# A change to a kernel

A Trainium2 kernel in Tile for eight cores. Each change is traced through the code before it is run; then its result is given, and at the end why.

## The reference

~~~python
import numpy as np
import jax
import jax.numpy as jnp
def _softmax(x, axis=-1):
    return jax.nn.softmax(x, axis=axis)
def _gelu(x):
    return jax.nn.gelu(x, approximate=True)
def _silu(x):
    return jax.nn.silu(x)
def _sigmoid(x):
    return jax.nn.sigmoid(x)
def _layernorm(x, axis=-1, eps=1e-5):
    m = jnp.mean(x, axis=axis, keepdims=True)
    v = jnp.var(x, axis=axis, keepdims=True)
    return (x - m) / jnp.sqrt(v + eps)
def _scatter_add(tgt, idx, src, axis=0):
    return tgt.at[idx].add(src)
def _segment_sum(src, seg, n):
    return jax.ops.segment_sum(src, seg, n)
kernel_name = 'mk_conv_preact_d1_conv_nchw128_9bf02f'
def setup_float32(seed: int = 0):
    np.random.seed(seed)
    _w = jnp.asarray
    def _rec_inputs():
        import jax
        import jax.numpy as jnp
        _gk = jax.random.key(0)
        x = -0.000296 + 1 * jax.random.normal(jax.random.fold_in(_gk, 1), (160, 128, 32, 32), jnp.float32)
        return x
    x = _rec_inputs()
    def _L0_conv_setup():
        import jax, jax.numpy as jnp
        import numpy as np
        N = 5
        IN_CH = 128
        OUT_CH = 128
        K = 3
        STRIDE = 1
        PAD = 1
        RES_DENOS = (3.0, 5.0)
        def _ste_floor(v):
            return v + jax.lax.stop_gradient(jnp.floor(v) - v)
        key = jax.random.key(0)
        kx, ku = jax.random.split(key)
        D = IN_CH * OUT_CH * K * K
        x = jax.random.normal(kx, (160, IN_CH, 32, 32), dtype=jnp.float32)
        U = jax.random.normal(ku, (N, D), dtype=jnp.float32) * jnp.sqrt(2.0 / D).astype(jnp.float32)
        return {'x': x, 'U': U}
    _L0_conv_all = _L0_conv_setup()
    _L0_conv_in = {k: v for k, v in _L0_conv_all.items() if k in ('U', )}
    del _L0_conv_all
    return {
        "x": x,
        "L0_conv_U": _L0_conv_in["U"],
    }
def reference_float32(x, L0_conv_U):
    import jax
    import jax.numpy as jnp
    def _L0_conv_ref(x, U):
        import jax, jax.numpy as jnp
        import numpy as np
        N = 5
        IN_CH = 128
        OUT_CH = 128
        K = 3
        STRIDE = 1
        PAD = 1
        RES_DENOS = (3.0, 5.0)
        def _ste_floor(v):
            return v + jax.lax.stop_gradient(jnp.floor(v) - v)
        beta = jnp.max(U)
        alpha = jnp.min(U)
        s1 = (beta - alpha) / RES_DENOS[0]
        v1 = s1 * _ste_floor(U / s1)
        s2 = s1 / RES_DENOS[1]
        v2 = s2 * _ste_floor((U - v1) / s2)
        w = (v1 + v2).reshape(OUT_CH * N, IN_CH, K, K)
        B, C, H, W = x.shape
        xb = x.reshape(B // N, N * C, H, W)
        act = jax.lax.conv_general_dilated(xb, w, window_strides=(STRIDE, STRIDE), padding=[(PAD, PAD), (PAD, PAD)], dimension_numbers=('NCHW', 'OIHW', 'NCHW'), feature_group_count=N)
        b2, c2, h2, w2 = act.shape
        return act.reshape(b2 * N, c2 // N, h2, w2)
    def _gn(v, G=32, eps=1e-5):
        B_, C_, H_, W_ = v.shape
        g = v.reshape(B_, G, C_ // G, H_, W_)
        m = jnp.mean(g, axis=(2, 3, 4), keepdims=True)
        s = jnp.var(g, axis=(2, 3, 4), keepdims=True)
        return ((g - m) / jnp.sqrt(s + eps)).reshape(v.shape)
    def _ln_c(v, eps=1e-6):
        m = jnp.mean(v, axis=1, keepdims=True)
        s = jnp.var(v, axis=1, keepdims=True)
        return (v - m) / jnp.sqrt(s + eps)
    def _ln_t(v, eps=1e-5):
        m = jnp.mean(v, axis=-1, keepdims=True)
        s = jnp.var(v, axis=-1, keepdims=True)
        return (v - m) / jnp.sqrt(s + eps)
    def _to_tokens(v):
        B_, C_, H_, W_ = v.shape
        return v.reshape(B_, C_, H_ * W_).transpose(0, 2, 1)
    def _from_tokens(t, like):
        B_, C_, H_, W_ = like.shape
        return t.transpose(0, 2, 1).reshape(B_, C_, H_, W_)
    x = x + _L0_conv_ref(_gn(x), L0_conv_U)
    return x
def setup_inputs():
    return {k: jnp.asarray(v).astype(jnp.bfloat16) for k, v in setup_float32(0).items()}
def reference(**inputs):
    out = reference_float32(**{k: v.astype(jnp.float32) for k, v in inputs.items()})
    return jax.tree.map(lambda v: v.astype(jnp.bfloat16), out)
~~~

## The kernel

This version passes the check below.

~~~python
import concourse.bass as bass
import concourse.tile as tile
from concourse import mybir
from concourse.libnrt import get_dma_mask_from_physical, logical_to_physical_core_id, PhysicalAddress
from concourse.masks import make_identity
BF = mybir.dt.bfloat16
F32 = mybir.dt.float32
ET = mybir.EngineType
ALU = mybir.AluOpType
ACTF = mybir.ActivationFunctionType
AX = mybir.AxisListType
N_ARMS = 256
COUNTS = (4, 4, 5, 5, 6)
BANK = 2
SLOTS = 3
MAGIC = 1.5 * 2.0**23
AHEAD = 6
def input_shard_spec():
    return {}
POS = [(s, p) for s in range(5) for p in range(COUNTS[s])]
FIRST = [sum(COUNTS[:s]) for s in range(5)]
N_POS = len(POS)
ALL, MOST = tuple(range(1, 8)), tuple(range(2, 8))
MAKERS = (
    [ALL] * 4,
    [ALL] * 4,
    [ALL] * 3 + [MOST, MOST[:5]],
    [ALL] * 2 + [MOST] * 3,
    [MOST] * 5 + [MOST[:2]],
)
def image_of(rank, j):
    s, p = POS[j]
    makers = MAKERS[s]
    if rank == 0:
        q = sum(map(len, makers)) + p
    elif rank in makers[p]:
        q = sum(map(len, makers[:p])) + makers[p].index(rank)
    else:
        return None
    return 5 * q + s if q < 32 else None
OWN = sum(image_of(0, j) is not None for j in range(N_POS))
MSGS = [(j, h, 2 * j + h) for j in range(4) for h in range(2)]
MSGS += [(j, None, (1, 2, 4, 6, 3, 0)[j % 6]) for j in range(4, N_POS)]
SINGLES = 20
GROUPS = (((1,), (2, 4), (5, 6), (3,), (7,)), ((1, 2), (4,), (5, 6), (3, 7)), ((1, 2), (4, 5, 6), (3, 7)))
def groups_of(m):
    return GROUPS[min(m, len(GROUPS) - 1)]
SEMS = {}
for _m, (_, _, _k) in enumerate(MSGS):
    for _g in range(len(groups_of(_m))):
        SEMS.setdefault((_k, _g), len(SEMS))
N_ARRIVED = len(SEMS)
def sem_of(r, m):
    (g,) = [i for i, rs in enumerate(groups_of(m)) if r in rs]
    return SEMS[MSGS[m][2], g]
def kernel(tc, ins, outs):
    nc = tc.nc
    x_d = ins["x"].rearrange("b c h w -> c b (h w)")
    u_d = ins["L0_conv_U"].rearrange("n (o k) -> n o k", o=128)
    u_flat = ins["L0_conv_U"].rearrange("n k -> (n k)")
    out_d = outs[0].rearrange("b c h w -> c b (h w)")
    share = 5 * 128 * 1152 // 8
    with (
        tc.sbuf_pool(name="keep", bufs=1) as keep,
        tc.sbuf_pool(name="work", bufs=3) as work,
        tc.psum_pool(name="ps_t", bufs=3) as ps_t,
        tc.psum_pool(name="ps_c", bufs=4) as ps_c,
        tc.psum_pool(name="ps_s", bufs=1) as ps_s,
        tc.manual_schedule(engines={ET.PE, ET.Activation, ET.DVE, ET.SP, ET.Pool}),
    ):
        recv = keep.tile([128, 7, SLOTS * BANK * 1024], BF, name="recv")
        every = keep.tile([2, 8, 1], F32, name="every")
        xt = [keep.tile([128, 2048], BF, name=f"x_{i}") for i in range((N_POS + 1) // 2)]
        def part(t, j, h=None):
            at = 1024 * (j % 2)
            return t[:, at : at + 1024] if h is None else t[:, at + 512 * h : at + 512 * h + 512]
        def xs(j, h=None):
            return part(xt[j // 2], j, h)
        ut = [keep.tile([128, 1152], BF, name=f"u_{s}") for s in range(5)]
        wt = [keep.tile([128, 9, 128], BF, name=f"w_{s}") for s in range(5)]
        xp = [keep.tile([128, 34, 34], BF, name=f"xp_{i}") for i in range(4)]
        piece = keep.tile([128, share // 128], BF, name="piece")
        with tc.collective(
            replica_groups=[list(range(8))],
            shared_outs=[recv[:], every[:]],
            sems=N_ARRIVED + SLOTS + 1,
        ) as cc:
            arrived = lambda r, m: cc.sems[sem_of(r, m)]
            ack = cc.sems[N_ARRIVED : N_ARRIVED + SLOTS]
            every_sem = cc.sems[N_ARRIVED + SLOTS]
            def load(items, ranged=False, eng=nc.sync, ranks=range(8)):
                for arm in tc.SwitchCoreId([eng.engine], n=N_ARMS):
                    r = arm.logical % 8
                    if r not in ranks:
                        continue
                    if ranged:
                        mine = u_flat[r * share : (r + 1) * share].rearrange("(p f) -> p f", p=128)
                        nc.sync.dma_start(out=piece[:], in_=mine)
                    for it in items:
                        if isinstance(it, tuple):
                            if any(image_of(r, j) is not None for j in range(N_POS) if POS[j][0] == it[1]):
                                eng.dma_start(out=ut[it[1]][:], in_=u_d[it[1]])
                        elif image_of(r, it) is not None and (r > 1 or it not in (6, 7) or eng is nc.gpsimd):
                            eng.dma_start(out=xs(it), in_=x_d[:, image_of(r, it), :])
            def target(it):
                return ut[it[1]][:] if isinstance(it, tuple) else xs(it)
            def gate(it):
                if it in scarce:
                    nc.vector.memset(target(it).bitcast(F32), 0.0)
                else:
                    nc.vector.memset(target(it)[:, :2], 0.0)
            load([0], ranged=True)
            nc.sync.dma_start(out=ut[0][:], in_=u_d[0])
            load([1])
            nc.sync.dma_start(out=ut[1][:], in_=u_d[1])
            warm = keep.tile([128, 512], BF, name="warm")
            nc.vector.memset(warm[:], 0.0)
            ones2 = keep.tile([2, 128], BF, name="ones2")
            nc.vector.memset(ones2[:], 1.0)
            half = keep.tile([128, 1], F32, name="half")
            nc.vector.memset(half[:], -0.5 + 2.0**-20)
            eps = keep.tile([128, 1], F32, name="eps")
            nc.vector.memset(eps[:], 1e-5)
            less_eps = keep.tile([128, 1], F32, name="less_eps")
            nc.vector.memset(less_eps[:], -1e-5)
            gmask = keep.tile([128, 128], F32, name="gmask")
            nc.vector.memset(gmask[:], 0.25)
            for t in xp:
                nc.vector.memset(t[:, 0:34:33, :], 0.0)
                nc.vector.memset(t[:, :, 0:34:33], 0.0)
            ident = keep.tile([128, 128], BF, name="ident")
            make_identity(nc, ident[:])
            ident15 = keep.tile([128, 128], BF, name="ident15")
            nc.vector.tensor_scalar(out=ident15[:], in0=ident[:], scalar1=15.0, scalar2=None, op0=ALU.mult)
            g3 = gmask[:].rearrange("p (g k) -> p g k", k=4)
            nc.gpsimd.affine_select(
                out=g3, in_=g3, pattern=[[-4, 32], [0, 4]], compare_op=ALU.is_ge,
                fill=0.0, base=0, channel_multiplier=1,
            )
            nc.gpsimd.affine_select(
                out=g3, in_=g3, pattern=[[4, 32], [0, 4]], compare_op=ALU.is_ge,
                fill=0.0, base=3, channel_multiplier=-1,
            )
            gmean = keep.tile([128, 128], BF, name="gmean")
            nc.gpsimd.tensor_scalar(
                out=gmean[:], in0=gmask[:], scalar1=1.0 / 1024, scalar2=0.0, op0=ALU.mult, op1=ALU.add
            )
            nc.gpsimd.memset(ut[2][:].bitcast(F32), 0.0)
            root = keep.tile([128, 1], F32, name="root")
            nc.scalar.activation(out=root[:], in_=eps[:], func=ACTF.Sqrt)
            def warm_up(n):
                for _ in range(n):
                    pd = ps_c.tile([128, 512], F32, name="ps")
                    nc.tensor.matmul(pd[:], lhsT=warm[:, :128], rhs=warm[:], start=True, stop=True)
            u3 = [u[:].rearrange("p (i t) -> p i t", t=9) for u in ut]
            turned, scaled = {}, {}
            def w_turn(s, a, b, pool=ps_t, name="pw"):
                pw = pool.tile([128, 3, 128], F32, name=name)
                for t in range(a, b):
                    nc.tensor.matmul(pw[:, t - a, :], lhsT=u3[s][:, :, t], rhs=ident15[:], start=True, stop=True)
                    turned[s, t] = pw[:, t - a : b - a, :]
            def w_scale(s, a, b, on_dve=False):
                pool, name = (work, "tf") if s else (keep, f"tf0_{a}")
                tf = pool.tile([128, b - a, 128], F32, name=name)
                src = turned[s, a][:, : b - a, :]
                if on_dve:
                    nc.vector.tensor_scalar(
                        out=tf[:], in0=src, scalar1=inv[:], scalar2=half[:], op0=ALU.mult, op1=ALU.add
                    )
                else:
                    nc.scalar.activation(out=tf[:], in_=src, func=ACTF.Identity, bias=half[:], scale=inv[:])
                scaled[s, a] = tf
            def w_round(s, a, b):
                first = max(k for t, k in scaled if t == s and k <= a)
                tf = scaled[s, first]
                nc.vector.tensor_scalar(
                    out=wt[s][:, a:b, :], in0=tf[:, a - first : b - first, :], scalar1=MAGIC, scalar2=-MAGIC, op0=ALU.add, op1=ALU.add
                )
            stats = {}
            def bn(j, h):
                if h == 0:
                    stats[j] = work.tile([128, 2, 6], F32, name="st")
                nc.vector.bn_stats(out=stats[j][:, h, :], in_=xs(j, h))
            def moments(j, mv, i):
                nc.vector.bn_aggr(out=mv[:, i, :], in_=stats[j][:])
                nc.vector.scalar_tensor_tensor(
                    out=mv[:, i, 1:2], in0=mv[:, i, 0:1], scalar=mv[:, i, 0:1], in1=mv[:, i, 1:2],
                    op0=ALU.mult, op1=ALU.add,
                )
            def spread(mv, n):
                pg = ps_s.tile([128, n, 2], F32, name="pt")
                nc.tensor.matmul(pg[:], lhsT=gmask[:], rhs=mv[:], start=True, stop=True)
                return pg
            junk = keep.tile([128, 1024], BF, name="junk")
            def sums(src, mv, i):
                n = src.shape[1]
                for k, func, scale in ((0, ACTF.Identity, 1.0 / 1024), (1, ACTF.Square, 1.0 / 32)):
                    nc.scalar.activation(
                        out=junk[:, :n], in_=src, func=func, scale=scale, accum_out=mv[:, i, k : k + 1]
                    )
            def group_mean(pg, n):
                gm = work.tile([128, n, 2], F32, name="gm")
                nc.vector.tensor_copy(out=gm[:], in_=pg[:])
                return gm
            def deviation(gm, n):
                var = work.tile([128, n], F32, name="var")
                for i in range(n):
                    nc.vector.scalar_tensor_tensor(
                        out=var[:, i : i + 1], in0=gm[:, i, 0:1], scalar=gm[:, i, 0:1], in1=gm[:, i, 1:2],
                        op0=ALU.mult, op1=ALU.subtract,
                    )
                nc.vector.tensor_scalar(
                    out=var[:], in0=var[:], scalar1=0.0, scalar2=-1.0, op0=ALU.min, op1=ALU.mult
                )
                std = work.tile([128, n], F32, name="std")
                nc.scalar.activation(out=std[:], in_=var[:], func=ACTF.Sqrt, bias=eps[:])
                return gm, std
            def scale_bias(gm, std, n):
                rstd = work.tile([128, n], F32, name="rstd")
                nc.vector.reciprocal(out=rstd[:], in_=std[:])
                nb = work.tile([128, n], F32, name="nb")
                nc.vector.scalar_tensor_tensor(
                    out=nb[:], in0=gm[:, :, 0], scalar=-1.0, in1=rstd[:], op0=ALU.mult, op1=ALU.mult
                )
                return [(rstd[:, i : i + 1], nb[:, i : i + 1]) for i in range(n)]
            def normalise(j, ab):
                nc.scalar.activation(
                    out=xp[j % len(xp)][:, 1:33, 1:33], in_=xs(j).rearrange("p (h w) -> p h w", w=32),
                    func=ACTF.Identity, bias=ab[1], scale=ab[0],
                )
            warm_up(6)
            mm = keep.tile([128, 2], BF, name="mm")
            folds = [[keep.tile([128, n], BF, name=f"fold_{i}_{n}") for n in (360, 180)] for i in range(2)]
            for i, op in enumerate((ALU.max, ALU.min)):
                nc.vector.tensor_tensor(out=folds[i][0][:], in0=piece[:, :360], in1=piece[:, 360:], op=op)
            for i, op in enumerate((ALU.max, ALU.min)):
                wide, narrow = folds[i]
                nc.vector.tensor_tensor(out=narrow[:], in0=wide[:, :180], in1=wide[:, 180:], op=op)
            for i, op in enumerate((ALU.max, ALU.min)):
                nc.vector.tensor_reduce(out=mm[:, i : i + 1], in_=folds[i][1][:], axis=AX.X, op=op, negate=i == 1)
            nc.gpsimd.tensor_copy(out=xs(2)[:, :1], in_=mm[:, 1:2])
            def fold(pm, j, ks):
                for k in ks:
                    nc.tensor.matmul(
                        pm[:], lhsT=gmean[:], rhs=xs(j)[:, 128 * k : 128 * k + 128], start=k == 0, stop=k == 7
                    )
            folded = keep.tile([128, 512], BF, name="folded")
            def squares(src, name):
                e2 = keep.tile([128, 1], F32, name=name)
                n = src.shape[1]
                nc.scalar.activation(out=junk[:, :n], in_=src, func=ACTF.Square, scale=1.0 / 32, accum_out=e2[:])
                return e2
            def spread_to(pg, e2s):
                for i, e2 in enumerate(e2s):
                    nc.tensor.matmul(pg[:], lhsT=gmask[:], rhs=e2[:], start=i == 0, stop=i == len(e2s) - 1)
            def column(name):
                return keep.tile([128, 1], F32, name=name)
            def mean_of(pm, name):
                mean, msq = column(name), column(name + "_sq")
                nc.vector.tensor_reduce(out=mean[:], in_=pm[:], axis=AX.X, op=ALU.add)
                nc.vector.scalar_tensor_tensor(
                    out=msq[:], in0=mean[:], scalar=mean[:], in1=eps[:], op0=ALU.mult, op1=ALU.subtract
                )
                return mean, msq
            def std_of(pg, msq, name):
                var, std = column(name + "_var"), column(name)
                nc.vector.scalar_tensor_tensor(
                    out=var[:], in0=pg[:], scalar=msq[:], in1=eps[:], op0=ALU.subtract, op1=ALU.max
                )
                nc.scalar.activation(out=std[:], in_=var[:], func=ACTF.Sqrt)
                return std
            def rows(j, a, b):
                return (
                    xp[j % len(xp)][:, 1 + a : 1 + b, 1:33],
                    xs(j)[:, 32 * a : 32 * b].rearrange("p (h w) -> p h w", w=32),
                )
            def act_rows(j, a, b, scale, bias):
                dst, src = rows(j, a, b)
                nc.scalar.activation(out=dst, in_=src, func=ACTF.Identity, bias=bias, scale=scale)
            e0 = squares(xs(0), "e0")
            pm0 = ps_c.tile([128, 128], F32, name="ps")
            fold(pm0, 0, range(5))
            pt = ps_c.tile([2, 128], F32, name="ps")
            nc.tensor.matmul(pt[:], lhsT=mm[:], rhs=ident[:], start=True, stop=True)
            fold(pm0, 0, range(5, 8))
            rm = keep.tile([2, 1], F32, name="rm")
            nc.vector.tensor_reduce(out=rm[:], in_=pt[:], axis=AX.X, op=ALU.max)
            cc.remote_dma_broadcast_einops(every[:], rm[:], remote_sem=every_sem, repeat="R p f -> S p R f")
            cc.wait_inc(every_sem, 16, acquire=[every[:]])
            scarce = [j for j in range(N_POS) if any(image_of(r, j) is None for r in range(8))] + [("u", 3), ("u", 4)]
            def clear(n):
                for _ in range(n):
                    nc.gpsimd.memset(target(scarce.pop(0)).bitcast(F32), 0.0)
            load(range(2, 4))
            load([4, 5], eng=nc.gpsimd)
            load([6, 7], eng=nc.gpsimd, ranks=[0, 1])
            pg0 = ps_s.tile([128, 1], F32, name="pt")
            spread_to(pg0, [e0])
            for a, b in ((0, 3), (3, 6), (6, 8)):
                w_turn(0, a, b)
            w_turn(0, 8, 9, ps_c, "ps")
            e1 = [squares(xs(1, 0), "e1_0")]
            mean0, msq0 = mean_of(pm0, "mean0")
            top = keep.tile([2, 1], BF, name="top")
            nc.vector.tensor_reduce(out=top[:], in_=every[:].rearrange("p r f -> p (r f)"), axis=AX.X, op=ALU.max)
            std0 = std_of(pg0, msq0, "std0")
            pr = ps_c.tile([128, 1], F32, name="ps")
            nc.tensor.matmul(pr[:], lhsT=ones2[:], rhs=top[:], start=True, stop=True)
            pm1 = ps_c.tile([128, 128], F32, name="ps")
            fold(pm1, 1, range(8))
            pg1 = ps_s.tile([128, 1], F32, name="pt")
            nc.tensor.matmul(pg1[:], lhsT=gmask[:], rhs=e1[0][:], start=True, stop=False)
            inv = column("inv")
            nc.vector.reciprocal(out=inv[:], in_=pr[:])
            rstd0 = column("rstd0")
            nc.vector.reciprocal(out=rstd0[:], in_=std0[:])
            w_scale(0, 0, 3)
            w_scale(0, 3, 6)
            w_scale(0, 6, 8)
            def dve_rows(a, b):
                dst, src = rows(0, a, b)
                nc.vector.tensor_scalar(
                    out=dst, in0=src, scalar1=mean0[:], scalar2=rstd0[:], op0=ALU.subtract, op1=ALU.mult
                )
            w_scale(0, 8, 9, on_dve=True)
            dve_rows(0, 13)
            w_round(0, 0, 1)
            w_round(0, 1, 3)
            nb0 = column("nb0")
            nc.vector.scalar_tensor_tensor(
                out=nb0[:], in0=mean0[:], scalar=-1.0, in1=rstd0[:], op0=ALU.mult, op1=ALU.mult
            )
            w_round(0, 3, 4)
            w_round(0, 4, 6)
            w_round(0, 8, 9)
            w_round(0, 6, 8)
            act_rows(0, 13, 17, rstd0[:], nb0[:])
            act_rows(0, 17, 32, rstd0[:], nb0[:])
            mean1, msq1 = column("mean1"), column("msq1")
            nc.scalar.activation(out=junk[:, :128], in_=pm1[:], func=ACTF.Identity, accum_out=mean1[:])
            nc.scalar.activation(
                out=msq1[:], in_=mean1[:], func=ACTF.Identity, bias=less_eps[:], scale=mean1[:]
            )
            e1.append(column("e1_1"))
            nc.vector.tensor_tensor_reduce(
                out=folded[:], in0=xs(1, 1), in1=xs(1, 1), scale=1.0 / 1024, scalar=0.0,
                op0=ALU.mult, op1=ALU.add, accum_out=e1[1][:],
            )
            s2 = column("s2")
            nc.vector.tensor_scalar(out=s2[:], in0=pr[:], scalar1=1.0 / 15.0, scalar2=None, op0=ALU.mult)
            clear(4)
            box = {}
            norm = {}
            before = [[] for _ in range(2 * N_POS)]
            amid = [[] for _ in range(2 * N_POS)]
            after = [[] for _ in range(2 * N_POS)]
            def at(where, k, f, *a, **kw):
                where[k].append(lambda: f(*a, **kw))
            def measure(js, halves=1):
                mv = box[js[0]] = work.tile([128, len(js), 2], F32, name="mv")
                for h in range(halves):
                    bn(js[0], h)
                if len(js) > 1:
                    sums(xs(js[1]), mv, 1)
            def conclude(js, halves=1):
                for h in range(halves, 2):
                    bn(js[0], h)
                moments(js[0], box[js[0]], 0)
            def finish(js):
                box[js[0]] = deviation(group_mean(spread(box[js[0]], len(js)), len(js)), len(js))
            def settle(js):
                for j, ab in zip(js, scale_bias(*box[js[0]], len(js))):
                    norm[j] = ab
            def norm_late(j):
                normalise(j, norm[j])
            def measure_act(j):
                box[j] = work.tile([128, 1, 2], F32, name="mv")
                sums(xs(j), box[j], 0)
            def settle_1():
                nc.tensor.matmul(pg1[:], lhsT=gmask[:], rhs=e1[1][:], start=False, stop=True)
                std1 = std_of(pg1, msq1, "std1")
                rstd1, nb1 = column("rstd1"), column("nb1")
                nc.vector.reciprocal(out=rstd1[:], in_=std1[:])
                nc.vector.scalar_tensor_tensor(
                    out=nb1[:], in0=mean1[:], scalar=-1.0, in1=rstd1[:], op0=ALU.mult, op1=ALU.mult
                )
                act_rows(1, 0, 17, rstd1[:], nb1[:])
                act_rows(1, 17, 32, rstd1[:], nb1[:])
            at(before, 1, settle_1)
            at(before, 1, measure, [2], 2)
            at(after, 1, conclude, [2], 2)
            at(before, 1, measure_act, 3)
            for j in (2, 3):
                at(amid, j, finish, [j])
                at(before, j + 1, settle, [j])
                at(before, j + 1, norm_late, j)
            for j in range(4, N_POS, 2):
                js = [i for i in (j, j + 1) if i < N_POS]
                at(before, 2 * j - 5, measure, js)
                at(after, 2 * j - 5, conclude, js)
                at(amid, 2 * j - 3, finish, js)
                at(before, 2 * j - 2, settle, js)
                at(before, 2 * j - 2, norm_late, j)
                if len(js) > 1:
                    at(before, 2 * j - 1, norm_late, j + 1)
            for s in range(1, 5):
                for c in range(3):
                    k = 2 * FIRST[s] - 6 + c
                    at(before, k, w_turn, s, 3 * c, 3 * c + 3)
                    at(before, k, w_scale, s, 3 * c, 3 * c + 3)
                    at(before, k + 1, w_round, s, 3 * c, 3 * c + 3)
            early, late = [("u", 2), 6, 8, 7, 9, 10, 11, 12], [13, ("u", 3), 14, 15, 16, 17, 18, ("u", 4), 19, 20, 21, 22, 23]
            for k, it in ((0, ("u", 2)), (1, 8), (2, 9), (3, 10), (4, 11), (5, 12)):
                at(after, k, gate, it)
            at(before, 6, load, early)
            for i, it in enumerate(late):
                at(after, 5 + i, gate, it)
            at(before, 18, load, late)
            def parts_of(j, h):
                return [(0, 12), (12, 16)] if j == h == 0 else [(0, 16)]
            def sent(r, j, h):
                if h is None:
                    return [(0, 32)]
                return parts_of(j, h) if r == 1 else [(0, 16)]
            for j in range(N_POS):
                s, _ = POS[j]
                pad = xp[j % len(xp)]
                for h in range(2):
                    for f in before[2 * j + h]:
                        f()
                    for a, b in parts_of(j, h):
                        ps = ps_c.tile([128, 512], F32, name="ps")[:, : 32 * (b - a)]
                        grid = ps.rearrange("p (h w) -> p h w", w=32)
                        top, end = 16 * h + a, 16 * h + b
                        whole = j == h == 0
                        for i, t in enumerate((0, 1, 2, 3, 4, 5, 8, 6, 7) if whole else (4, 0, 1, 2, 3, 5, 6, 7, 8)):
                            if i == 5 and a == 0:
                                for f in amid[2 * j + h]:
                                    f()
                            dy, dx = divmod(t, 3)
                            y0, y1, x0, x1 = top, end, 0, 32
                            if not whole or i:
                                y0, y1 = max(top, 1 - dy), min(end, 33 - dy)
                                x0, x1 = max(0, 1 - dx), min(32, 33 - dx)
                            nc.tensor.matmul(
                                grid[:, y0 - top : y1 - top, x0:x1], lhsT=wt[s][:, t, :],
                                rhs=pad[:, y0 + dy : y1 + dy, x0 + dx : x1 + dx],
                                start=i == 0, stop=i == 8,
                            )
                        x = xs(j, h)[:, 32 * a : 32 * b]
                        nc.vector.scalar_tensor_tensor(
                            out=x, in0=ps, scalar=s2[:], in1=x, op0=ALU.mult, op1=ALU.add
                        )
                    for f in after[2 * j + h]:
                        f()
            def columns(at, h):
                return slice(at, at + 1024) if h is None else slice(at + 512 * h, at + 512 * h + 512)
            def spot(j):
                return (bank(j) % SLOTS * BANK + j % BANK) * 1024
            def step(v):
                return v[1] - v[0] if len(v) > 1 else 1
            def bank(j):
                return j // BANK
            for arm in tc.SwitchCoreId([ET.Pool, ET.SP], n=N_ARMS):
                me = arm.logical % 8
                chip = arm.logical - me
                phys = lambda rank: PhysicalAddress.from_phys(
                    logical_to_physical_core_id(chip + rank, arm.node_id_4), node_id=arm.node_id_4
                )
                if me:
                    to = phys(0)
                    mask = get_dma_mask_from_physical(arm.pa.phys, to.phys)
                    owned = SLOTS - 2
                    for m, (j, h, _) in enumerate(MSGS):
                        if image_of(me, j) is None:
                            continue
                        if bank(j) > owned:
                            owned = max(bank(j), SLOTS)
                            cc.wait_inc(ack[owned % SLOTS], 1, block_collective=True)
                        there, here = columns(spot(j), h).start, columns(1024 * (j % 2), h).start
                        for a, b in sent(me, j, h):
                            cc.remote_dma(
                                recv[:, me - 1, there + 32 * a : there + 32 * b], xt[j // 2][:, here + 32 * a : here + 32 * b],
                                remote_sem=arrived(me, m), pid=to.pnc, routing_id=to.rid, dma_engine_mask=mask,
                            )
                else:
                    cc.wait_entry_barrier(synchronizes=[recv[:]])
                    def rows_of(h):
                        return slice(0, 1024) if h is None else slice(512 * h, 512 * h + 512)
                    def own(m):
                        j, h, _ = MSGS[m]
                        if image_of(0, j) is not None:
                            nc.sync.dma_start(out=out_d[:, image_of(0, j), rows_of(h)], in_=xs(j, h))
                    own(0)
                    for m, (j, h, _) in enumerate(MSGS):
                        rows = rows_of(h)
                        for g in groups_of(m):
                            if g is groups_of(m)[-1] and m + 1 < len(MSGS):
                                own(m + 1)
                            rs = [r for r in g if image_of(r, j) is not None]
                            if rs:
                                cols = columns(spot(j), h)
                                count = sum(
                                    get_dma_mask_from_physical(phys(r).phys, arm.pa.phys).bit_count()
                                    * len(sent(r, j, h))
                                    for r in rs
                                )
                                cc.wait_inc(
                                    arrived(rs[0], m), count, acquire=[recv[:, r - 1, cols] for r in rs]
                                )
                                for part_ in [[r] for r in rs] if j == SINGLES else [rs]:
                                    bs = [image_of(r, j) for r in part_]
                                    nc.sync.dma_start(
                                        out=out_d[:, bs[0] : bs[-1] + 1 : step(bs), rows],
                                        in_=recv[:, part_[0] - 1 : part_[-1] : step(part_), cols],
                                    )
                            if j % BANK < BANK - 1 or h == 0:
                                continue
                            for r in g:
                                if all(image_of(r, i) is None for i in range(N_POS) if bank(i) == bank(j) + SLOTS):
                                    continue
                                back = get_dma_mask_from_physical(arm.pa.phys, phys(r).phys)
                                at = spot(j - j % BANK)
                                cc.remote_sem_update(
                                    ack[bank(j) % SLOTS], pid=phys(r).pnc, routing_id=phys(r).rid,
                                    dma_engine_mask=back & -back, release=[recv[:, r - 1, at : at + 1024 * BANK]],
                                )
~~~

## The check

Each version is built for the chip and then run in the instruction-level simulator with its race detector on. The run must end, and the outputs must be finite and agree with the reference within bounds. A version can fail by a data race, a semaphore race, a deadlock, NaN or inf, wrong values, a read of memory that it has not written, or a refusal by the build. The simulator fills memory that was never written with NaN and refuses most reads of bytes that still belong to an earlier tile. Tile gives a tile its slot at its first write; tiles of one tag take their slots in the order in which the code first writes them, while other ready work may be reordered; a deadlock over slots is found when the kernel is built. The race detector takes semaphore waits and drains, with what follows from them, as order. Queue order serves between TensorE's matmuls and transposes, except in the row-tile case below; on another engine it does not order a compute instruction's write after an earlier compute instruction's read, whatever the distance. It also counts as data races, when nothing orders them, two engines on one PSUM bank and 32-partition quadrant, reads included; two matmuls from different row tiles of one tiling mode into one bank and quadrant; and two Pool instructions in which different Q7 cores both read or both write the same 16 partitions, the cores being counted from each operand's start partition. A wait on an engine's compute instruction covers its earlier compute instructions. Most reads of SBUF or PSUM bytes last written under another tensor's name are refused, padding included.

## Change 1, to the kernel above

~~~diff
--- before.py
+++ after.py
@@ -414,8 +414,8 @@
                 at(after, k, gate, it)
             at(before, 6, load, early)
             for i, it in enumerate(late):
-                at(after, 5 + i, gate, it)
-            at(before, 18, load, late)
+                at(after, 6 + i, gate, it)
+            at(before, 19, load, late)
             def parts_of(j, h):
                 return [(0, 12), (12, 16)] if j == h == 0 else [(0, 16)]
             def sent(r, j, h):
~~~

### Trace

1. The hunk has two lines.
   - `at(after, 5 + i, gate, it)` becomes `6 + i`. The 13 items of `late` are now gated in `after[6]`..`after[18]` instead of `after[5]`..`after[17]`. It touches `xt[6]`..`xt[11]`, `ut[3]` and `ut[4]` through DVE memsets.
   - `at(before, 18, load, late)` becomes 19. It touches the SP DMA writes of the same tiles. No semaphore, tag, PSUM bank or shape changes.

2. Gate against load. `late` runs i=0 (13), i=1 (`("u", 3)`), i=6 (18), i=7 (`("u", 4)`), i=12 (23). The last gate falls in `after[18]`. `before[19]` comes next in the trace loop, at j=9, h=1. Every memset therefore still precedes its load, and the DMA is ordered after it as a write after a write. This closes with `for f in after[2 * j + h]`, run before the next trip's `before`.

3. Neighbouring loads. `at(before, 6, load, early)` writes `xs(12)`, columns 0..1023 of `xt[6]`. Gate 13 in `after[6]` writes columns 1024..2047 of the same tile, by `at = 1024 * (j % 2)`. The bytes are disjoint, so nothing new arises there.

4. Weights. `w_turn(3, ...)` sits at `k = 2 * FIRST[s] - 6 + c`, with FIRST[3]=13, so k=20, 21, 22. The load at 19 precedes 20. For s=4, FIRST=18, so k=30..32. Both `ut[3]` and `ut[4]` are loaded before they are read.

5. Images. The first readers come from `at(before, 2 * j - 5, measure, js)`.
   - j=12: `before[19]`, js=[12, 13].
   - j=14: `before[23]`, js=[14, 15].
   - j=22: `before[39]`, js=[22, 23].
   
   Images from 14 on have room. The pair [12, 13] lands in the very list that now holds the load.

6. Which comes first within `before[19]`? `at` appends, and the lists run in append order. The loop `for j in range(4, N_POS, 2)` registers `measure` ahead of the block holding `at(before, 19, load, late)`. So `before[19]` runs `measure([12, 13])` first and `load(late)` afterwards. In the old version the load stood in `before[18]`, a whole half earlier.

7. What does `measure([12, 13])` read? `bn(12, 0)` reads `xs(12)`, loaded by `early`, which is sound. `sums(xs(js[1]), mv, 1)` reads all 1024 columns of `xs(13)` on ScalarE. In program order the last writer of these bytes is the gate in `after[6]`. The DMA, traced later, becomes a write after that read and waits for it. Tile tracks this, so it is no race, and the read cannot see the image.

8. Are those bytes written, or NaN? `gate` zeroes the whole target only if the item is in `scarce`. Position 13 is (s=3, p=0), with `MAKERS[3] = [ALL] * 2 + [MOST] * 3`, in total 7+7+6+6+6=32. For rank 0, q=32, so `image_of` gives None and 13 is scarce. For s=2 the total is 21+6+5=32, so 8..12 are scarce too, while 0..7 are not (28+p is at most 31). `scarce` starts 8, 9, 10, 11, 12, 13, and `clear(4)` pops 8..11. Hence 13 is still listed, and `nc.vector.memset(target(it).bitcast(F32), 0.0)` clears all 1024 columns. The read finds zeros, not unwritten memory.

9. Follow the zeros. `mv[:, 1, :]` is (0, 0). `finish([12, 13])` in `amid[21]` spreads this by group: mean 0, second moment 0. `deviation` gives var 0, and std = sqrt(1e-5), about 0.00316. `settle` in `before[22]` gives rstd about 316 and nb 0. All are finite.

10. `norm_late(13)` runs in `before[23]`, after the load is traced, so it reads the real image there. The image has deviation near 1, so the right scale is near 1. `xp[1]` gets values about 316 times too large, still well within bf16. The conv and `scalar_tensor_tensor(... scalar=s2 ...)` add that oversized result to x. True conv output is roughly 0.13 (1152 weights of about 0.0037), so it becomes about 40 beside x near 1.

11. Who is hit? `image_of(r, 13)` for ranks 1..7 is 5*(0..6)+3, seven real images: 3, 8, 13, ..., 33. All are sent to rank 0 and stored in `out_d`. Rank 0 has no image there. No later instruction recomputes the statistics of 13.

12. Does anything stop the run earlier? The SP load now waits for ScalarE's `sums`. ScalarE's earlier work does not depend on any item of `late`, so no cycle forms. Semaphore counts and message order are untouched.

13. Weighing: the statistics of position 13 are certain, on every schedule, to be taken from the gate's zeros. No race, NaN, unwritten read or hang precedes it. The forecast is finite outputs with seven images far outside the bounds.

Verdict before the run: it gives wrong values (chance of passing: 3 in 100).

### Result

The version gave wrong values.

~~~text
AssertionError: relative error 8.532301e+00 > 2e-2
assert 8.532301212910163 < 0.02
~~~

## Trying a fix

Steps 6 to 10 found it: `before[19]` runs `measure([12, 13])` ahead of `load(late)`, so `xs(13)` still holds the gate's zeros. Relative error 8.532301 against 2e-2 fits rstd near 316. The load must follow the gates in `after[18]` and precede `before[19]`.

~~~diff
--- before.py
+++ after.py
@@ -416,5 +416,5 @@
             for i, it in enumerate(late):
                 at(after, 6 + i, gate, it)
-            at(before, 19, load, late)
+            at(after, 18, load, late)
             def parts_of(j, h):
                 return [(0, 12), (12, 16)] if j == h == 0 else [(0, 16)]
~~~

`after[18]` holds the gate of 23 and then the load, by append order, so all 13 gates still precede their DMAs and `measure([12, 13])` reads the loaded image. ScalarE's `sums` now waits for that DMA, which waits for DVE gates and DMAs traced earlier, so no cycle forms. Tiles, counts and space stay as they were. Weights 3 and 4 are read from `before[20]` on. The remaining risk is a fault that the wrong values hid. Chance of passing: 95 in 100.

The patched version passed the check.

The run confirms that the load of `late` is in time once it is traced in `after[18]`, behind the gate of 23 and ahead of `measure([12, 13])`; it was not run on a chip. The patch cures the fault. Both gates and load stay later than before the change. Given up is only the load's place behind the other calls of `before[19]`. The try asked slightly too much in saying that the load must precede `before[19]`: it need only precede `measure([12, 13])`, so it could also stay in `before[19]` if it were registered ahead of that call.

## Why change 1 failed

Tile keeps traced order: a read takes whatever the last write traced before it left, and a load traced after the read waits for it. The deferred lists therefore have to place each load ahead of the first reader, which for an image is its statistics.

Before the change the load stood in `before[18]`, one half ahead of that reader, and the last gate in `after[17]` came ahead of the load. The moved gates did no harm, because the load was still traced behind the last of them in `after[18]`.

A chip would be harmed too: the program itself takes the statistics from zeros (not run).

The trace in hindsight. The forecast was right, and by the real cause. Steps 6 and 7 decided it: append order in `before[19]`, then the read of `xs(13)` ahead of its load. Step 8 separated wrong values from NaN through `scarce`. The size of the error fits step 10's figure of about 40 on step 11's seven images, if the printed ratio is an L2 measure, which the message does not show. The result settles that nothing in step 12 stopped the run earlier. Step 7's reliance on Tile's dependency tracking agrees with the finite result. The patched version changes only where the load is traced, and its pass bears out the same cause.

To carry over. When a load moves to a later slot in a list of deferred calls, find the first reader of each item, statistics included, and check append order within a shared slot. A buffer cleared beforehand turns a late load into finite wrong values.
